# A change to a kernel

A Trainium2 kernel in Tile. Each change is traced through the code before it is run; then its result is given, and at the end why.

## The inputs

From the reference program:

~~~python
kernel_name = 'mk_adj_preln_d1_adj_256_c98efe'
def setup_inputs(seed: int = 0):
    np.random.seed(seed)
    _w = jnp.asarray
    def _rec_inputs():
        import jax
        import jax.numpy as jnp
        _gk = jax.random.key(seed)
        x = 7.22e-05 + 1 * jax.random.normal(jax.random.fold_in(_gk, 1), (32, 512, 256), jnp.float32)
        _w = (1.0 + jnp.arange(512, dtype=jnp.float32)) ** -0.5
        _w = _w / _w.mean()
        _pij = jnp.clip(0.0625 * _w[:, None] * _w[None, :], 0.0, 1.0)
        _a = jax.random.uniform(jax.random.fold_in(_gk, 2), (32, 512, 512)) < _pij
        _a = jnp.logical_or(_a, jnp.swapaxes(_a, -1, -2))
        _a = jnp.logical_or(_a, jnp.eye(512, dtype=bool))
        _af = _a.astype(jnp.float32)
        adj = _af
        return x, adj
    x, adj = _rec_inputs()
    def _L0_gnn_setup():
        import jax, jax.numpy as jnp
        import numpy as np
        from jax import lax
        DIM = 256
        EPS = 1e-05
        def _bn(h, g, b, m, v):
            scale = g / jnp.sqrt(v + EPS)
            return h * scale[None, :, None] + (b - m * scale)[None, :, None]
        def _conv1d(h, w, pad):
            return lax.conv_general_dilated(h, w, window_strides=(1,), padding=[(pad, pad)], dimension_numbers=('NCH', 'OIH', 'NCH'))
        key = jax.random.key(seed)
        ks = jax.random.split(key, 16)
        bs, n, d = (16, 2048, DIM)
        s = 0.05
        return {'x': jax.random.normal(ks[0], (bs, n, d), jnp.float32), 'mask': jnp.ones((bs, n, n), jnp.float32), 'w_se': jax.random.normal(ks[1], (3, d), jnp.float32) * s, 'b_se': jnp.zeros((3,), jnp.float32), 'conv1_w': jax.random.normal(ks[2], (d, d, 1), jnp.float32) * s, 'bn1_g': jnp.ones((d,), jnp.float32), 'bn1_b': jnp.zeros((d,), jnp.float32), 'bn1_m': jnp.zeros((d,), jnp.float32), 'bn1_v': jnp.ones((d,), jnp.float32), 'conv2_w': jax.random.normal(ks[3], (d, d, 17), jnp.float32) * s, 'bn2_g': jnp.ones((d,), jnp.float32), 'bn2_b': jnp.zeros((d,), jnp.float32), 'bn2_m': jnp.zeros((d,), jnp.float32), 'bn2_v': jnp.ones((d,), jnp.float32), 'w_msg': jax.random.normal(ks[4], (d, d), jnp.float32) * s, 'b_msg': jnp.zeros((d,), jnp.float32), 'w_ih': jax.random.normal(ks[5], (3 * d, 2 * d), jnp.float32) * s, 'b_ih': jnp.zeros((3 * d,), jnp.float32), 'w_hh': jax.random.normal(ks[6], (3 * d, d), jnp.float32) * s, 'b_hh': jnp.zeros((3 * d,), jnp.float32)}
    _L0_gnn_all = _L0_gnn_setup()
    _L0_gnn_in = {k: v for k, v in _L0_gnn_all.items() if k in ('w_se', 'b_se', 'conv1_w', 'bn1_g', 'bn1_b', 'bn1_m', 'bn1_v', 'conv2_w', 'bn2_g', 'bn2_b', 'bn2_m', 'bn2_v', 'w_msg', 'b_msg', 'w_ih', 'b_ih', 'w_hh', 'b_hh', )}
    del _L0_gnn_all
    return {
        "x": x,
        "adj": adj,
        "L0_gnn_w_se": _L0_gnn_in["w_se"],
        "L0_gnn_b_se": _L0_gnn_in["b_se"],
        "L0_gnn_conv1_w": _L0_gnn_in["conv1_w"],
        "L0_gnn_bn1_g": _L0_gnn_in["bn1_g"],
        "L0_gnn_bn1_b": _L0_gnn_in["bn1_b"],
        "L0_gnn_bn1_m": _L0_gnn_in["bn1_m"],
        "L0_gnn_bn1_v": _L0_gnn_in["bn1_v"],
        "L0_gnn_conv2_w": _L0_gnn_in["conv2_w"],
        "L0_gnn_bn2_g": _L0_gnn_in["bn2_g"],
        "L0_gnn_bn2_b": _L0_gnn_in["bn2_b"],
        "L0_gnn_bn2_m": _L0_gnn_in["bn2_m"],
        "L0_gnn_bn2_v": _L0_gnn_in["bn2_v"],
        "L0_gnn_w_msg": _L0_gnn_in["w_msg"],
        "L0_gnn_b_msg": _L0_gnn_in["b_msg"],
        "L0_gnn_w_ih": _L0_gnn_in["w_ih"],
        "L0_gnn_b_ih": _L0_gnn_in["b_ih"],
        "L0_gnn_w_hh": _L0_gnn_in["w_hh"],
        "L0_gnn_b_hh": _L0_gnn_in["b_hh"],
    }
~~~

## The kernel

This version passes the check below. Parts that the changes do not touch are left out, as marked.

~~~python
from contextlib import ExitStack
import concourse.bass as bass
import concourse.tile as tile
from concourse import mybir
from concourse.masks import make_identity
from concourse._compat import with_exitstack
F32 = mybir.dt.float32
AF = mybir.ActivationFunctionType
ALU = mybir.AluOpType
PSUM = bass.MemoryType.PSUM
P = 128
EPS = 1e-5
TAPS = 17
PAD = 8
_VECS = [
    ("bn1_g", 2), ("bn1_b", 2), ("bn1_m", 2), ("bn1_v", 2),
    ("bn2_g", 2), ("bn2_b", 2), ("bn2_m", 2), ("bn2_v", 2),
    ("b_ih", 6), ("b_hh", 6),
]
_COL = {}
_NCOL = 0
for _n, _w in _VECS:
# ... lines 23 to 25 left out
G = 4
U = 29
Q = 18
STARTS = (0, 116, 252, 388, 523, 658, 793, 928)
NG = len(STARTS) - 1
UG = max(j - i for i, j in zip(STARTS, STARTS[1:]))
PER = (STARTS[-1] - STARTS[1]) / (NG - 1) / U
TURNED = 8
LEAD = 9
LONE = 6
ORDER = (3, 0, 4, 2, 1)
GSCALE = (0.5, -0.5, -1.0 / 6.0, 1.0 / 6.0, 1.0)
# ... lines 38 to 53 left out
):
    nc = tc.nc
    B, N, D = x.shape
    NT = N // P
    ND = D // P
    NH, NZ, RV = ND * UG, 2 * ND * UG, ND * (UG + 1)
    def sizes(g):
        nu = STARTS[g + 1] - STARTS[g]
        return nu, ND * nu, 2 * ND * nu, ND * (nu + 1)
    const = ctx.enter_context(tc.tile_pool(name="const", bufs=1))
    front = ctx.enter_context(tc.tile_pool(name="front", bufs=2))
    cv = ctx.enter_context(tc.tile_pool(name="cv", bufs=1))
    dram = ctx.enter_context(tc.tile_pool(name="dram", bufs=1, space=bass.MemoryType.DRAM))
    acc = ctx.enter_context(tc.tile_pool(name="acc", bufs=3, space=PSUM))
    gps = ctx.enter_context(tc.tile_pool(name="gps", bufs=3, space=PSUM))
    first_ctx = ExitStack()
    cps = first_ctx.enter_context(tc.tile_pool(name="cps", bufs=2, space=PSUM))
    ctx.enter_context(tc.manual_schedule())
    late = None
    now = 5.0
    LAG = 0.6
    def elements(t):
        n = 1
        for k in t.shape[1:]:
            n *= k
        return n
    class Engine:
        def __init__(self, engine, fixed, each):
            self.engine, self.fixed, self.each, self.free = engine, fixed, each, 0.0
        def behind(self, other):
            self.free = max(self.free, other.free + 0.1)
        def __getattr__(self, name):
            def issue(*tiles, **more):
                size = max(elements(t) for t in tiles if hasattr(t, "shape"))
                self.free = max(self.free, now) + self.fixed + self.each * size
                getattr(self.engine, name)(*tiles, **more)
            return issue
    dve, act = Engine(nc.vector, 0.12, 0.00108), Engine(nc.scalar, 0.16, 0.0009)
    def matmul(ps, lhsT, rhs, **more):
        nonlocal now
        now += max(0.223, 0.005 + elements(ps) / 600.0)
        nc.tensor.matmul(ps, lhsT, rhs, **more)
    def turn(ps, a):
        nonlocal now
        now += 0.11
        nc.tensor.transpose(ps, a, ident)
    def keep_warm(n):
        for _ in range(n):
            nc.tensor.transpose(unused[:, :P], ident, ident)
    def matmul_sum(ps, pairs):
        for i, (lhsT, rhs) in enumerate(pairs):
            matmul(ps, lhsT, rhs, start=(i == 0), stop=(i == len(pairs) - 1))
    def bank():
        return gps.tile([P, N], F32, name="ps_g")
    LATER = []
    def later(t, f):
        LATER.append((t, f))
        LATER.sort(key=lambda e: e[0])
    def settle():
        while LATER:
            LATER.pop(0)[1]()
    STORES = []
    def store_at(t, dst, src):
        todo = [lambda: nc.gpsimd.dma_start(dst, src)]
        def run():
            if todo:
                todo.pop()()
        STORES.append(run)
        later(t, run)
    def settle_stores():
        while STORES:
            STORES.pop(0)()
    XS, HT, HB, HR, HR_AT, HG, XN, XR = {}, {}, {}, {}, {}, {}, {}, {}
    NORMS, NORM_AT = {}, {}
    ARRIVES = (0.0, 7.0, 11.0, 13.0)
    HD = {b: dram.tile([P, ND, N], F32, name=f"hd{b}") for b in range(B)}
    XD_ = {b: dram.tile([N, D], F32, name=f"xd{b}") for b in range(TURNED, B)}
    CD = {b: dram.tile([P, ND, N], F32, name=f"cd{b}") for b in range(B)}
    ND_ = {(b, d): dram.tile([P, N], F32, name=f"nd{b}_{d}") for b in range(B) for d in range(ND)}
    begun = told = 0
    def fetch(b, xs=None):
        XS[b] = front.tile([P, NT, D], F32, name="x_sb", bufs=2) if xs is None else xs
        step = NT // 2 if b == 0 else NT
        for c in range(0, NT, step):
            nc.sync.dma_start(
                XS[b][:, c : c + step], x[b].rearrange("(c p) d -> p c d", p=P)[:, c : c + step]
            )
    def load(b, xs=None):
        if b not in XS:
            fetch(b, xs)
        NORMS[b] = norm(b)
        NORM_AT[b] = max(now + 7.0, 50.0) if b >= G else ARRIVES[b]
    def load_row(b):
        if b not in HR:
            settle_stores()
            HR[b] = front.tile([P, ND, N], F32, name="hT", bufs=2)
            nc.sync.dma_start(HR[b], HD[b])
            HR_AT[b] = now + 8.0
    def load_graph(b):
        if b < B and b not in HG and begun > b:
            settle_stores()
            HG[b] = front.tile([P, ND, N], F32, name="hTg", bufs=1)
            nc.sync.dma_start(HG[b], HD[b])
    def load_gates(b):
        if b >= B or b in HB:
            return
        settle_stores()
        HB[b] = late.tile([P, ND, N], F32, name="hTb", bufs=2)
        nc.sync.dma_start(HB[b], HD[b])
    def load_conv(b):
        if b < B and b not in XC and evacuated.get(b, 1e9) <= now:
            XC[b] = late.tile([P, ND, N], F32, name="xconv", bufs=2)
            nc.sync.dma_start(XC[b], CD[b])
            XC_AT[b] = now + 7.0
    def residual(b):
        if b not in XC or b in RES or now < XC_AT[b]:
            return
        dve.tensor_tensor(XC[b], XC[b], HB[b], op=ALU.add)
        RES[b] = 1e9
        def relu():
            act.activation(XC[b], XC[b], AF.Relu)
            RES[b] = act.free + LAG
        later(dve.free + 0.3, relu)
    def load_sums(b, d):
        if b < B and (b, d) not in XN:
            settle_stores()
            XN[b, d] = late.tile([P, N], F32, name="xnb", bufs=2)
            nc.sync.dma_start(XN[b, d], ND_[b, d])
    fetch(0)
    fetch(1)
    vec = const.tile([P, _NCOL], F32)
    nc.sync.dma_start(vec, vecs)
    w1 = const.tile([P, ND, D], F32)
    nc.sync.dma_start(w1, conv1_w)
    prep_ctx = ExitStack()
    prep = prep_ctx.enter_context(tc.tile_pool(name="prep", bufs=1))
    wraw = prep.tile([P, ND, 2, 3, 3, D], F32)
    nc.gpsimd.memset(wraw[:, :, 0, 0, 0, :], 0.0)
    wflat = wraw.rearrange("p i a b c o -> p i (a b c) o")
    wmsg = const.tile([P, ND, D + 3], F32)
    bmsg = const.tile([P, D + 3], F32)
    ident = const.tile([P, P], F32)
    make_identity(nc, ident)
    mhalf = const.tile([P, 4], F32)
    nc.gpsimd.memset(mhalf, -0.5)
    def rsqrt(dst, var):
        n = dst.shape[-1]
        t = front.tile([P, 4], F32, name="veps")
        dve.tensor_scalar(t[:, :n], var, EPS, None, op0=ALU.add)
        nc.gpsimd.tensor_tensor(dst, t[:, :n], mhalf[:, :n], op=ALU.pow)
    def bn_affine(name):
        g, bb, m, v = (vec[:, _COL[f"{name}_{k}"] : _COL[f"{name}_{k}"] + ND] for k in "gbmv")
        sc = const.tile([P, ND], F32, name=f"{name}_scale")
        sh = const.tile([P, ND], F32, name=f"{name}_shift")
        rs = front.tile([P, ND], F32, name="bn_rs")
        rsqrt(rs, v)
        dve.tensor_tensor(sc, g, rs, op=ALU.mult)
        t = front.tile([P, ND], F32, name="bn_t")
        dve.tensor_tensor(t, m, sc, op=ALU.mult)
        dve.tensor_tensor(sh, bb, t, op=ALU.subtract)
        return sc, sh
    h1 = const.tile([P, Q * RV], F32)
    def input_of(g):
        return h1[:, : Q * sizes(g)[3]].rearrange("p (q i v) -> p q i v", q=Q, i=ND)
    def zeros(g):
        at = input_of(g)
        for b in range(B + 1):
            v = U * b - STARTS[g]
            if 0 <= v <= sizes(g)[0]:
                nc.gpsimd.memset(at[:, : Q if v == sizes(g)[0] else LEAD, :, v : v + 1], 0.0)
                if v > 0:
                    nc.gpsimd.memset(at[:, Q - 1 : Q, :, v - 1 : v], 0.0)
    zeros(0)
    class Graphs:
        def __init__(self):
            self.masks, self.asked = {}, 0
            self.aug = front.tile([P, NT, 5], F32, name="aug", bufs=1)
            self.augr = front.tile([P, NT, 4, 32], F32, name="augr", bufs=1)
            self.augl = front.tile([P, NT, 32], F32, name="augl", bufs=1)
            nc.gpsimd.memset(self.aug, 1.0)
            nc.gpsimd.memset(self.augr, 0.0)
            nc.gpsimd.memset(self.augl, -1.0)
            self.left = front.tile([P, P], F32, name="left", bufs=1)
            self.right = front.tile([P, N], F32, name="right", bufs=1)
        def ask(self, more):
            for k in range(self.asked, min(self.asked + more, NT * B)):
                b, c = k // NT, k % NT
                m = self.masks[b, c] = front.tile([P, N], F32, name="m_sb", bufs=4)
# ... lines 242 to 252 left out
    def norm(b):
        xs = XS[b]
        st = front.tile([P, NT, 6], F32, name="st")
        mv = front.tile([P, NT, 2], F32, name="mv")
        rstd = front.tile([P, NT], F32, name="rstd")
        shift = front.tile([P, NT], F32, name="shift")
# ... lines 259 to 266 left out
        for c0 in range(0, NT, step):
# ... lines 268 to 272 left out
            for c in range(c0, c0 + step):
                act.activation(
                    xs[:, c, :], xs[:, c, :], AF.Identity if b < TURNED else AF.Relu,
                    bias=shift[:, c : c + 1], scale=rstd[:, c : c + 1],
                )
                if c % 2:
                    yield act.free + LAG
    def norm_some(b):
        if now < NORM_AT[b]:
            return False
        NORM_AT[b] = next(NORMS[b], NORM_AT[b])
        if NORMS[b].gi_frame is None:
            del NORMS[b]
        return True
    def norm_t(b, d):
        xn = XS[b]
        if d == 0:
            settle_stores()
            HT[b] = front.tile([P, ND, N], F32, name="hT", bufs=2)
        ps = bank()
        for c in range(NT):
            turn(ps[:, c * P : (c + 1) * P], xn[:, c, d * P : (d + 1) * P])
        act.activation(HT[b][:, d, :], ps, AF.Relu)
        if d == ND - 1:
            XS.pop(b)
            store_at(act.free + 0.4, HD[b], HT[b])
    def conv1(g, b, o):
        hT = HT[b] if g == 0 else HR[b]
        v0, at = U * b - STARTS[g], input_of(g)
        first, last = max(0, -v0), min(U, sizes(g)[0] - v0)
        n0 = Q * first - LEAD if first else 0
        n1 = Q * last + LEAD if last < U else N
        ps = bank()
        matmul_sum(
            ps[:, : n1 - n0],
            [(w1[:, i, o * P : (o + 1) * P], hT[:, i, n0:n1]) for i in range(ND)],
        )
        full = N // Q if last == U else last + 1
        parts = [
            (slice(LEAD, Q), first, full - first, Q * first),
# ... lines 313 to 320 left out
        if last == U:
# ... lines 322 to 324 left out
            )
    def fives(src, n, rv, new, again=None):
        flat = src.rearrange("p q e -> p (q e)")
        def get(k, some=n):
            return src[:, k : k + 3 * some - 2 : 3, :]
        def sub(dst, a, b):
            some = n if a < 3 else n - 1
            dve.tensor_tensor(dst[:, :some, :], get(a, some), get(b, some), op=ALU.subtract)
            if a > 2:
                at = [src[:, 3 * n - 3 + b, :], flat[:, (b - 3) * rv + 1 : (b - 2) * rv + 1]]
                dve.tensor_tensor(
                    dst[:, some, :], flat[:, (a - 3) * rv + 1 : (a - 2) * rv + 1], at[b > 2],
                    op=ALU.subtract,
                )
        def less2(dst, a, b):
            dve.scalar_tensor_tensor(dst, a, -2.0, b, op0=ALU.mult, op1=ALU.add)
        d1 = new()
# ... lines 342 to 364 left out
    def phases(name, n, rv, bufs):
        t = cv.tile([P, n * RV], F32, name=name, bufs=bufs)
        return t[:, : n * rv].rearrange("p (q e) -> p q e", e=rv)
    def operands(g):
        rv = sizes(g)[3]
        h = h1[:, : Q * rv].rearrange("p (q e) -> p q e", q=Q)
        for x1 in fives(h, 6, rv, lambda: phases("x1", 6, rv, 2), again=True):
            yield None
            if x1 is not None:
                yield from fives(x1, 2, rv, lambda: phases("x2", 2, rv, 6))
    def ends(x2, rv):
        xd = phases("xd", 2, rv, 2)
        d0 = x2[:, 0, :]
        d02 = bass.AP(d0.tensor, d0.offset, [d0.ap[0], (1, 2), (1, rv)])
        dve.tensor_tensor(
            xd, d02, x2[:, 1:2, :].to_broadcast([P, 2, rv]), op=ALU.subtract
        )
        return xd
    WD = [dram.tile([P, 3, ND, D], F32, name=f"wd{n}") for n in range(25)]
    def taps_of(get, new, inplace):
        t = new()
        dve.scalar_tensor_tensor(t, get(1), 2.0, get(0), op0=ALU.mult, op1=ALU.add)
        dve.scalar_tensor_tensor(t, get(2), 4.0, t, op0=ALU.mult, op1=ALU.add)
        yield t
        yield get(0)
        yield get(2)
        t = new()
        dve.tensor_tensor(t, get(0), get(1), op=ALU.subtract)
        dve.tensor_tensor(t, t, get(2), op=ALU.add)
        yield t
        s = t if inplace else new()
        dve.scalar_tensor_tensor(s, get(1), 2.0, t, op0=ALU.mult, op1=ALU.add)
        yield s
    WS, W_AT = [], []
    def new_w():
        return cv.tile([P, 3, ND, D], F32, name="w", bufs=3)
    def weights_first():
        outer = [
            taps_of(
                lambda k, i=i: wraw[:, i, :, :, k, :],
                lambda i=i: prep.tile([P, 2, 3, D], F32, name=f"g{i}", bufs=1),
                True,
            )
            for i in range(ND)
        ]
        for j1 in ORDER:
            g = []
            for o in outer:
                g.append(next(o))
                yield 0.0
            inner = [
                taps_of(
                    lambda k, i=i: g[i][:, :, k, :],
                    lambda i=i: prep.tile([P, 2, D], F32, name=f"gg{i}", bufs=2),
                    False,
                )
                for i in range(ND)
            ]
            for j2 in ORDER:
                gg = []
                for i in range(ND):
                    gg.append(next(inner[i]))
                    yield 0.0
                yield dve.free + 0.1
                w = new_w()
                for i in range(ND):
                    act.activation(
                        w[:, :2, i, :], gg[i], AF.Copy, scale=GSCALE[j1] * GSCALE[j2]
                    )
                nc.scalar.dma_start(WD[len(WS)][:, :2], w[:, :2])
                WS.append(w)
                W_AT.append(act.free + LAG)
                yield 0.0
    def weights_again(m):
        w = new_w()
        k = slice(1, 2) if m % 25 == LONE else slice(0, 2 if m < 50 else 3)
        nc.sync.dma_start(w[:, k], WD[m % 25][:, k])
        WS.append(w)
        W_AT.append(now + 7.0)
    thirds = set()
    def third_weight(m):
        if m in thirds or m % 25 == LONE:
            return
        thirds.add(m)
        w = WS[m]
        dve.tensor_tensor(w[:, 2], w[:, 0], w[:, 1], op=ALU.add)
        later(dve.free + 0.4, lambda: nc.gpsimd.dma_start(WD[m % 25][:, 2], w[:, 2]))
        W_AT[m] = dve.free + LAG
    SUMS = []
    summed_to = 0
    sums_at = 0.0
    read = 0
    def sum_all(to=1e9):
        nonlocal summed_to
        while SUMS and summed_to < to:
            summed_to += 1
            SUMS.pop(0)[1]()
    def summed(g):
        nonlocal read
        y = None
        _, nh, nz, _ = sizes(g)
        def columns(name, **more):
            return cv.tile([P, NZ], F32, name=name, **more)[:, :nz]
        def add(dst, a, b, op=ALU.add):
            SUMS.append((sums_at, lambda: dve.tensor_tensor(dst, a, b, op=op)))
        def onto(f, z, op=ALU.add):
            SUMS.append((
                sums_at, lambda: dve.tensor_tensor(y[:, :, f], y[:, :, f], z, op=op)
            ))
        def more(dst, a, k, b, op=ALU.add):
            SUMS.append((
                sums_at, lambda: dve.scalar_tensor_tensor(dst, a, k, b, op0=ALU.mult, op1=op)
            ))
        def both(dst, ps):
            nonlocal bank_at, sums_at
            act.activation(dst.rearrange("p (h n) -> p h n", h=2), ps, AF.Copy)
            bank_at = sums_at = act.free + LAG
        for j1 in ORDER:
            got = yield
            sum_all(read)
            n3 = columns("n", bufs=2)
            both(n3, got)
            got = yield
            sum_all()
            settle()
            z = cv.tile([P, 3 * NZ], F32, name="z")[:, : 3 * nz].rearrange("p (e n) -> p e n", e=3)
            zends = z[:, 0:3:2, :]
            both(z[:, 0, :], got)
            add(z[:, 0, :], z[:, 0, :], n3)
            got = yield
            both(z[:, 2, :], got)
# ... lines 496 to 507 left out
            if j1 == 3:
                def first(z=z):
                    nonlocal y
                    y = cv.tile([P, 9 * NZ], F32, name="y")[:, : 9 * nz].rearrange("p (e f n) -> p e f n", e=3, f=3)
                    for f in range(3):
                        later(dve.free + 0.1, lambda f=f: act.activation(
                            y[:, :, f], z, AF.Copy, scale=float(1 << f)
                        ))
                SUMS.append((None, first))
            elif j1 in (0, 4):
                onto(j1 // 2, z)
            else:
                for f in range(3):
                    onto(f, z, ALU.subtract if (f, j1) == (1, 2) else ALU.add)
        SUMS.append((sums_at, lambda: EVAC.extend(
            (dve.free + 0.3, y, g, b, o) for b in batches(g) for o in range(ND)
        )))
        yield
    EVAC, PARTS = [], []
    def batches(g):
        return range(STARTS[g] // U, (STARTS[g + 1] - 1) // U + 1)
    def evacuate():
        t, y, g, b, o = EVAC[0]
        if now < t or act.free > now + 0.3 or len(PARTS) > 2 and now < PARTS[-3]:
            return False
        EVAC.pop(0)
        nu, nh, _, _ = sizes(g)
        v0 = U * b - STARTS[g]
        first, last = max(0, -v0), min(U, nu - v0)
        c = o * nu + v0 + first
        part = late.tile([P, Q * U], F32, name="part", bufs=3)[:, : Q * (last - first)]
        act.activation(
            part.rearrange("p (u h k) -> p k h u", h=2, k=9),
            y.rearrange("p e f (h n) -> p (e f) h n", h=2)[:, :, :, c : c + last - first],
            AF.Identity, bias=bn2_sh[:, o : o + 1], scale=bn2_sc[:, o : o + 1],
        )
        act.free += 0.7
        PARTS.append(act.free + 5.0)
        n0, n1 = Q * first, min(Q * last, N)
        later(act.free + 0.4, lambda: nc.gpsimd.dma_start(CD[b][:, o, n0:n1], part[:, : n1 - n0]))
        if o == ND - 1 and last == U:
            evacuated[b] = PARTS[-1]
        return True
    AHEAD = 3
    XC, XC_AT, RES, evacuated = {}, {}, {}, {}
    X2, X_AT, XD = [], [], {}
    at_product = 0
    wide = in_product = exp_waits = False
    pair = None
    freed, made, made_at, bank_at = -1, 0, 0.0, 0.0
    def all_operands():
        for g in range(NG):
            yield from operands(g)
    xs = all_operands()
    def operand_some():
# ... lines 563 to 565 left out
        if len(X2) == 25 * (made - 1) and now < made_at:
            return False
        got = next(xs)
        if got is not None:
            X2.append(got)
            X_AT.append(dve.free + LAG)
            if len(X2) % 25 == 21:
                freed = len(X2) // 25
        return True
    prepare, prepare_at = weights_first(), 26.0
    def prepare_some():
        nonlocal prepare_at
        if len(WS) >= 25 or len(WS) >= at_product + 3 or now < prepare_at:
            return False
        prepare_at = next(prepare)
        return True
    def convolution():
        nonlocal at_product, cps, wide, in_product, pair
        def product(ps, *terms, clear=(True, True)):
            for o in range(ND):
                pairs = [
                    (w[:, k, i, o * P : (o + 1) * P], t[:, at + i * (nu + 1) : at + i * (nu + 1) + nu])
                    for k, t, at in terms
                    for i in range(ND)
                ]
                for n, (lhsT, rhs) in enumerate(pairs):
                    matmul(
                        ps[:, o * nu : (o + 1) * nu], lhsT, rhs,
                        start=(n == 0 and clear[o]), stop=(n == len(pairs) - 1),
                        skip_group_check=True,
                    )
        done = None
        def hand():
            nonlocal done, in_product
            in_product = False
            if done is not None:
                got, done = done, None
                sums.send(got)
        for g in range(NG):
            sums = summed(g)
            next(sums)
            nu, nh, nz, rv = sizes(g)
            if g == 1:
                first_ctx.close()
                cps = ctx.enter_context(tc.tile_pool(name="cps2", bufs=1, space=PSUM))
                pair = cps.tile([P, 2, N], F32, name="ps_c")
                matmul(pair[:, 1, :NH], ident, h1[:, :NH], start=True, stop=True)
                wide = True
            for n in range(25):
                at_product = m = 25 * g + n
                if n == 6:
                    yield lambda: not EVAC
                while 25 <= len(WS) < min(m + 3, 25 * NG):
                    weights_again(len(WS))
                if m == 24:
                    yield lambda: len(WS) >= 25
                if late is None and len(WS) >= 25:
                    late_pools()
                yield lambda: len(X2) > m and len(WS) > m
                if 25 <= m + 1 < 50 and W_AT[m + 1] <= now:
                    third_weight(m + 1)
                for k in (m, m + 1):
                    if 25 <= k < len(X2) and k not in XD and k % 25 != LONE:
                        XD[k] = ends(X2[k], sizes(k // 25)[3])
                        X_AT[k] = dve.free + LAG
                yield max(X_AT[m], W_AT[m], bank_at if g > 0 else 0.0)
                if exp_waits:
                    yield lambda: not exp_waits
                    yield bank_at
                if 25 <= m < 50:
                    third_weight(m)
                    yield W_AT[m]
                w, x2 = WS[m], X2[m]
                if g == 0:
                    ps = cps.tile([P, N], F32, name="ps_c")[:, :nz]
                    d0, d1, d2 = (x2[:, 0, :], 0), (x2[:, 1, :], 0), (x2[:, 0, :], 1)
                    product(ps[:, :nh], *[(0, *d0)][n == LONE :], (1, *d1))
                    hand()
                    yield now
                    product(ps[:, nh:], *[(0, *d1)][n == LONE :], (1, *d2))
                else:
                    in_product = True
                    ps = pair[:, :, :nh]
                    if n == LONE:
                        for k in range(2):
                            product(ps[:, k, :], (1, x2[:, 1 - k, :], k), clear=(True, False))
                    else:
                        product(ps[:, 0, :], (2, x2[:, 1, :], 0), clear=(True, False))
                        act.activation(ps[:, 1, :], ps[:, 0, :], AF.Copy)
                        yield act.free + LAG
                        for k in range(2):
                            product(ps[:, k, :], (k, XD[m][:, k, :], 0), clear=(False, False))
                        del XD[m]
                WS[m] = X2[m] = None
                done = ps if g > 0 else ps.rearrange("p (h n) -> p h n", h=2)
                if g > 0:
                    later(now + 0.3, hand)
                at_product = m + 1
                yield now
                if g > 0:
                    yield lambda: done is None
            hand()
    def late_pools():
        nonlocal late, wih, whh
        prep_ctx.close()
        late = ctx.enter_context(tc.tile_pool(name="late", bufs=1))
        whh = late.tile([P, ND, 3 * D], F32, name="whh")
        wih = late.tile([P, 2 * ND, 3 * D], F32, name="wih")
        nc.sync.dma_start(whh, w_hh)
        nc.sync.dma_start(wih, w_ih)
    wih = whh = None
    def messages(b, msg, c):
        ps = bank()[:, : D + 3]
        matmul_sum(ps, [(HG[b][:, i, c * P : (c + 1) * P], wmsg[:, i, :]) for i in range(ND)])
        dve.tensor_tensor(msg[:, c, :], ps[:, :D], bmsg[:, :D], op=ALU.add)
        dve.tensor_tensor(gr.aug[:, c, :3], ps[:, D:], bmsg[:, D:], op=ALU.add)
        if c % 2:
            m = msg[:, c - 1 : c + 1, :]
            later(dve.free + 0.3, lambda: act.activation(m, m, AF.Relu))
    def factors():
        aug, augl = gr.aug, gr.augl
        sq = front.tile([P, NT, 3], F32, name="sq")
        dve.tensor_tensor(sq, aug[:, :, :3], aug[:, :, :3], op=ALU.mult)
        dve.tensor_reduce(aug[:, :, 4:5], sq, axis=mybir.AxisListType.X, op=ALU.add)
        dve.tensor_scalar(augl[:, :, :3], aug[:, :, :3], 2.0, None, op0=ALU.mult)
        dve.tensor_scalar(augl[:, :, 3:4], aug[:, :, 4:5], -1.0, None, op0=ALU.mult)
        dve.tensor_copy(
            gr.augr[:, :, :, :5], aug[:, :, None, :].to_broadcast([P, NT, 4, 5])
        )
    def factors_t():
        settle_stores()
        ps = bank()
        turn(ps[:, :P], gr.augl.rearrange("p c k -> p (c k)"))
        act.activation(gr.left, ps[:, :P], AF.Copy)
        ps = bank()
        for c in range(NT):
            turn(ps[:, c * P : (c + 1) * P], gr.augr[:, c].rearrange("p r k -> p (r k)"))
        act.activation(gr.right, ps, AF.Copy)
    def kernel_exp(at):
        nonlocal now, bank_at, exp_waits
        exp_waits = False
        if not wide:
            extra = acc.tile([P, N], F32, name="ps_acc")
        else:
            extra = pair[:, 1, :]
        pss = [extra, bank(), bank(), bank()]
        for c in range(NT):
            k = slice(32 * c, 32 * c + 5)
            nc.tensor.matmul(
                pss[c], gr.left[k, :], gr.right[k, :], start=True, stop=True,
                tile_position=(32 * c, 0),
            )
# ... lines 718 to 720 left out
    def masked(b, at, c):
        if (b, c) not in gr.masks:
            gr.ask(NT * b + c + 1 - gr.asked)
        if b < TURNED:
            m, ps = gr.masks.pop((b, c)), bank()
            for k in range(NT):
                turn(ps[:, k * P : (k + 1) * P], m[:, k * P : (k + 1) * P])
            part = at[:, :, c * P : (c + 1) * P]
            dve.tensor_tensor(part, ps.rearrange("p (k n) -> p k n", k=NT), part, op=ALU.mult)
            gr.ask(1)
            return
# ... lines 732 to 734 left out
    def gather(b, msg, at, d):
        ps = bank()
        matmul_sum(ps, [(msg[:, c, d * P : (d + 1) * P], at[:, c, :]) for c in range(NT)])
        sums = gr.right if d == 0 else at[:, 0, :]
        act.activation(sums, ps, AF.Copy)
        store_at(act.free + 0.4, ND_[b, d], sums)
    XB = x.rearrange("b (k i) d -> b i k d", i=32)
    OB = out.rearrange("b (k i) d -> b i k d", i=32)
    def blocks(t, rows, o):
        for g in range(P // 32):
            at = o * P + 32 * g
            nc.sync.dma_start(
                t[32 * g : 32 * g + 32, :].rearrange("i (k j) -> i k j", j=32),
                rows[:, :, at : at + 32],
            )
    def load_res(b, o):
        if b < B and (b, o) not in XR:
            XR[b, o] = late.tile([P, N], F32, name="res", bufs=2)
            blocks(XR[b, o], XB[b], o)
    def begin(b):
        nonlocal begun, turning
        if b >= TURNED:
            yield lambda: b not in NORMS
            yield NORM_AT[b]
            xs = XS.pop(b)
            nc.gpsimd.dma_start(XD_[b].rearrange("(c p) d -> p c d", p=P), xs)
            yield now + 7.0
            xb = xs.rearrange("p c d -> p (c d)").rearrange("p (o n) -> p o n", o=ND)
            for o in range(ND):
                blocks(xb[:, o, :], XD_[b].rearrange("(k i) d -> i k d", i=32), o)
            yield now + 8.0
            settle_stores()
            HT[b] = front.tile([P, ND, N], F32, name="hT", bufs=2)
            turning = True
            for o in range(ND):
                dve.transpose(HT[b][:, o, :], xb[:, o, :])
                if o < ND - 1:
                    yield dve.free
            yield dve.free + 0.4
            nc.gpsimd.dma_start(HD[b], HT[b])
            begun, turning = b + 1, False
            if b + 2 < B:
                load(b + 2)
# ... lines 778 to 781 left out
        yield NORM_AT[b]
        turning = True
        for d in range(ND):
            norm_t(b, d)
# ... lines 786 to 790 left out
    def rows(g, b):
        nonlocal made, made_at
        for o in range(ND):
            conv1(g, b, o)
            if o == ND - 1 and b == batches(g)[-1]:
                made, made_at = g + 1, act.free + LAG
            yield now
        HT.pop(b, None)
    def graph(b):
# ... lines 800 to 807 left out
        msg = front.tile([P, NT, D], F32, name="msg", bufs=1)
# ... lines 809 to 818 left out
        at = front.tile([P, NT, N], F32, name="at", bufs=1)
        if in_product:
            exp_waits = True
            yield lambda: not in_product
            yield bank_at
# ... lines 824 to 834 left out
    def gates(b):
# ... lines 836 to 840 left out
        hT = HB[b]
        x_in = []
        def cols(o, g):
            return slice(g * D + o * P, g * D + (o + 1) * P)
        def products(ps, o, g, ks, then=None, of=None, clear=True):
            sources = ((whh, 0), (wih, 0), (wih, ND))
            of = of or ks
# ... lines 848 to 861 left out
        def mix_next(r, ps_n, z, o, s):
            act.activation(
                r[:, s], ps_n[:, s], AF.Tanh,
                bias=vec[:, _COL["b_ih"] + 2 * ND + o : _COL["b_ih"] + 2 * ND + o + 1],
            )
            later(act.free + 0.3, lambda: mix_last(r, z, o, s))
        def mix_last(r, z, o, s):
            load_res(b, o)
            y = XR[b, o]
            if is_last(o):
                dve.tensor_tensor(z[:, s], z[:, s], r[:, s], op=ALU.mult)
                dve.transpose(r[:, s], z[:, s])
                dve.tensor_tensor(y[:, s], r[:, s], y[:, s], op=ALU.add)
                later(dve.free + 0.4, lambda: store(y, o, s))
                return
            t = late.tile([P, N], F32, name="o_sb")
            dve.tensor_tensor(t, hT[:, o, :], r, op=ALU.subtract)
            dve.scalar_tensor_tensor(t, z, 1.0, t, op0=ALU.add, op1=ALU.mult)
            dve.scalar_tensor_tensor(r, t, 0.5, r, op0=ALU.mult, op1=ALU.add)
            later(dve.free, lambda: leave(r, t, y, o))
        def leave(r, t, y, o):
            dve.transpose(t, r)
            dve.tensor_tensor(y, t, y, op=ALU.add)
            later(dve.free + 0.4, lambda: store(y, o, slice(0, N)))
        def is_last(o):
            return b == B - 1 and o == ND - 1
        def mix_ahead(z, o):
            load_res(b, o)
            y = XR[b, o]
            zh, turned = (late.tile([P, Q * U], F32, name="part", bufs=3)[:, :N] for _ in range(2))
            dve.scalar_tensor_tensor(zh, z, 1.0, hT[:, o, :], op0=ALU.add, op1=ALU.mult)
            dve.tensor_scalar(z, z, -0.5, 0.5, op0=ALU.mult, op1=ALU.add)
            dve.transpose(turned, zh)
            dve.scalar_tensor_tensor(y, turned, 0.5, y, op0=ALU.mult, op1=ALU.add)
        def store(y, o, s):
            for g in range(P // 32):
                at = slice(32 * g, 32 * g + 32)
                queue = nc.gpsimd if s.stop - s.start == N else nc.scalar if g % 2 else nc.sync
                queue.dma_start(
                    OB[b][:, s.start // 32 : s.stop // 32, o * P + 32 * g : o * P + 32 * g + 32],
                    y[at, s].rearrange("i (k j) -> i k j", j=32),
                )
            if s.stop == N:
                del XR[b, o]
                later(now + 12.0, lambda: load_res(b + 1, o))
        for o in range(ND):
            r = z = None
            def reset():
                nonlocal r
                settle()
                if b == 0:
                    load_res(b, o)
                r = late.tile([P, N], F32, name="r", bufs=2)
                act.activation(r, ps_r, AF.Tanh, bias=brz[:, o : o + 1], scale=0.5)
            def hidden_half(ps_h, s=slice(0, N)):
                act.activation(
                    ps_h[:, s], ps_h[:, s], AF.Identity, bias=bn[:, o : o + 1], scale=0.5
                )
            halves = []
            hidden_at = 0.0
            def reset_hidden():
                nonlocal hidden_at
                while halves:
                    ps, s = halves.pop(0)
                    dve.scalar_tensor_tensor(
                        ps[:, s], r[:, s], 1.0, ps[:, s], op0=ALU.add, op1=ALU.mult
                    )
                    hidden_at = dve.free + 0.3
            def reset_later(ps_h, s=slice(0, N)):
                halves.append((ps_h, s))
                later(act.free + 0.3, reset_hidden)
            def update():
                nonlocal z
                z = late.tile([P, N], F32, name="z")
                act.activation(
                    z, ps_z, AF.Tanh, bias=brz[:, ND + o : ND + o + 1], scale=0.5
                )
            def mix(ps_n, s=slice(0, N)):
                later(now + 0.3, lambda r=r, z=z, o=o: mix_next(r, ps_n, z, o, s))
            ps_r = acc.tile([P, N], F32, name="ps_acc")
            ps_h = None
            yield from products(ps_r, o, 0, (0,), of=(0, 2))
            if o == 0:
                ps_h = acc.tile([P, N], F32, name="ps_acc")
# ... lines 946 to 957 left out
            if ps_h is None and not is_last(o):
                ps_h = acc.tile([P, N], F32, name="ps_acc")
# ... lines 960 to 962 left out
            else:
                parts = []
                for s in (slice(0, N - P), slice(N - P, N)):
                    ps = acc.tile([P, N], F32, name="ps_acc")
# ... lines 967 to 975 left out
            ps_z = acc.tile([P, N], F32, name="ps_acc")
# ... lines 977 to 1000 left out
    def sum_some():
        if not SUMS:
            return False
        if EVAC if SUMS[0][0] is None else SUMS[0][0] > max(now, dve.free) + 0.1:
            return False
        sum_all(summed_to + 1)
        return True
    def norm_ahead():
        for b in list(NORMS)[:2]:
            if (b < G or told >= b - 3) and norm_some(b):
                return True
        return False
    def background():
        nonlocal turn_of
        if norm_ahead():
            return True
        near = at_product + 2
        first = [(len(WS), prepare_some), (len(X2), operand_some)]
        for n, some in sorted(first, key=lambda e: e[0]):
            if n < near and some():
                return True
        if sum_some():
            return True
        for m in range(max(25, at_product), min(len(WS), 50)):
            if m not in thirds and m % 25 != LONE and W_AT[m] <= now:
                third_weight(m)
                return True
        for _ in range(3):
            turn_of += 1
            if (operand_some, norm_ahead, prepare_some)[turn_of % 3]():
                return True
        return False
    def fill():
        while LATER and LATER[0][0] <= now:
            LATER.pop(0)[1]()
        if EVAC:
            evacuate()
        while dve.free < now + 1.5 and background():
            pass
    def all_graphs():
        for b in range(B):
            yield from graph(b)
    def all_begins():
        for b in range(G, B):
            yield lambda: b in XS and not rows_wait
            yield from begin(b)
    rows_wait = turning = False
    def all_rows():
        nonlocal rows_wait
# ... lines 1050 to 1053 left out
        for g in range(1, NG):
            for b in batches(g):
# ... lines 1056 to 1058 left out
                if b == batches(g)[0]:
                    zeros(g)
                rows_wait = True
                load_row(b)
                if b + 1 in batches(g) and b + 1 < begun:
# ... lines 1064 to 1066 left out
                del HR[b]
                rows_wait = b + 1 in HR
    def all_gates():
        yield lambda: late is not None
        for b in range(B):
            yield from gates(b)
# ... lines 1073 to 1082 left out
    unused, waits = acc.tile([P, N], F32, name="ps_acc"), 0
# ... lines 1084 to 1090 left out
    bn2_sc, bn2_sh = bn_affine("bn2")
    brz = const.tile([P, 2 * ND], F32)
# ... lines 1093 to 1097 left out
    bn = const.tile([P, ND], F32)
# ... lines 1099 to 1103 left out
    spare = cv.tile([P, 9 * NZ], F32, name="y")
    for b in (2, 3):
        at = (b - 2) * NT * D
# ... lines 1107 to 1115 left out
    while streams:
        names = [k for k in streams if hold[k] is None or hold[k]()]
        able = [k for k in names if ready[k] <= now]
        if not able:
            now += 0.25
            assert now < 1e4
            waits += 1
            if waits > 2 and not HB:
                keep_warm(2)
            fill()
# ... lines 1126 to 1141 left out
_OUT = ((32, 512, 256), "float32")
_L = "L0_gnn_"
def _rows(a):
    import numpy as _np
    a = _np.asarray(a)
    return _np.ascontiguousarray(a.reshape((-1, P) + a.shape[1:]).swapaxes(0, 1))
def kernel(**inputs):
# ... lines 1149 to 1170 left out
    for name, a in sent.items():
        a = _np.ascontiguousarray(a)
        arrays[f"in_{name}_dram"] = a
        args.append(nc.dram_tensor(f"in_{name}_dram", a.shape, _mybir.dt.from_np(a.dtype), kind="ExternalInput").ap())
    shape, dtype = _OUT
    args.append(nc.dram_tensor("out_0_dram", shape, _mybir.dt.from_np(_np.dtype(dtype)), kind="ExternalOutput").ap())
# ... lines 1177 to 1181 left out
~~~

## The check

Each version is built for the chip and then run in the instruction-level simulator with its race detector on. The run must end, and the outputs must be finite and agree with the reference within bounds. A version can fail by a data race, a semaphore race, a deadlock, NaN or inf, wrong values, a read of memory that it has not written, or a refusal by the build. The simulator fills memory that was never written with NaN and refuses most reads of bytes that still belong to an earlier tile. Tile gives a tile its slot at its first write; tiles of one tag take their slots in the order in which the code first writes them, while other ready work may be reordered; a deadlock over slots is found when the kernel is built. The race detector takes semaphore waits and drains, with what follows from them, as order. Queue order serves between TensorE's matmuls and transposes, except in the row-tile case below; on another engine it does not order a compute instruction's write after an earlier compute instruction's read, whatever the distance. It also counts as data races, when nothing orders them, two engines on one PSUM bank and 32-partition quadrant, reads included; two matmuls from different row tiles of one tiling mode into one bank and quadrant; and two Pool instructions in which different Q7 cores both read or both write the same 16 partitions, the cores being counted from each operand's start partition. A wait on an engine's compute instruction covers its earlier compute instructions. Most reads of SBUF or PSUM bytes last written under another tensor's name are refused, padding included.

## Change 1, to the kernel above

~~~diff
--- before.py
+++ after.py
@@ -146,7 +146,7 @@
     def load_row(b):
         if b not in HR:
             settle_stores()
-            HR[b] = front.tile([P, ND, N], F32, name="hT", bufs=2)
+            HR[b] = front.tile([P, ND, N], F32, name="hR", bufs=2)
             nc.sync.dma_start(HR[b], HD[b])
             HR_AT[b] = now + 8.0
     def load_graph(b):
@@ -288,7 +288,10 @@
         xn = XS[b]
         if d == 0:
             settle_stores()
-            HT[b] = front.tile([P, ND, N], F32, name="hT", bufs=2)
+            HT[b] = (
+                front.tile([P, ND, N], F32, name="hR", bufs=2) if b < G
+                else front.tile([P, ND, N], F32, name="hT", bufs=1)
+            )
         ps = bank()
         for c in range(NT):
             turn(ps[:, c * P : (c + 1) * P], xn[:, c, d * P : (d + 1) * P])
@@ -397,7 +400,9 @@
         yield s
     WS, W_AT = [], []
     def new_w():
-        return cv.tile([P, 3, ND, D], F32, name="w", bufs=3)
+        return [cv.tile([P, 2, ND, D], F32, name="w", bufs=3), None]
+    def new_third():
+        return cv.tile([P, ND, D], F32, name="w3", bufs=2)
     def weights_first():
         outer = [
             taps_of(
@@ -429,16 +434,21 @@
                 w = new_w()
                 for i in range(ND):
                     act.activation(
-                        w[:, :2, i, :], gg[i], AF.Copy, scale=GSCALE[j1] * GSCALE[j2]
+                        w[0][:, :, i, :], gg[i], AF.Copy, scale=GSCALE[j1] * GSCALE[j2]
                     )
-                nc.scalar.dma_start(WD[len(WS)][:, :2], w[:, :2])
+                nc.scalar.dma_start(WD[len(WS)][:, :2], w[0])
                 WS.append(w)
                 W_AT.append(act.free + LAG)
                 yield 0.0
     def weights_again(m):
         w = new_w()
-        k = slice(1, 2) if m % 25 == LONE else slice(0, 2 if m < 50 else 3)
-        nc.sync.dma_start(w[:, k], WD[m % 25][:, k])
+        if m % 25 == LONE:
+            nc.sync.dma_start(w[0][:, 1], WD[m % 25][:, 1])
+        else:
+            if m >= 50:
+                w[1] = new_third()
+                nc.sync.dma_start(w[1], WD[m % 25][:, 2])
+            nc.sync.dma_start(w[0], WD[m % 25][:, :2])
         WS.append(w)
         W_AT.append(now + 7.0)
     thirds = set()
@@ -447,8 +457,9 @@
             return
         thirds.add(m)
         w = WS[m]
-        dve.tensor_tensor(w[:, 2], w[:, 0], w[:, 1], op=ALU.add)
-        later(dve.free + 0.4, lambda: nc.gpsimd.dma_start(WD[m % 25][:, 2], w[:, 2]))
+        w[1] = new_third()
+        dve.tensor_tensor(w[1], w[0][:, 0], w[0][:, 1], op=ALU.add)
+        later(dve.free + 0.4, lambda: nc.gpsimd.dma_start(WD[m % 25][:, 2], w[1]))
         W_AT[m] = dve.free + LAG
     SUMS = []
     summed_to = 0
@@ -477,8 +488,15 @@
             ))
         def both(dst, ps):
             nonlocal bank_at, sums_at
-            act.activation(dst.rearrange("p (h n) -> p h n", h=2), ps, AF.Copy)
-            bank_at = sums_at = act.free + LAG
+            if len(ps) == 1:
+                act.activation(dst, ps[0], AF.Copy)
+            else:
+                for k, half in enumerate(ps):
+                    n = half.shape[-1]
+                    act.activation(dst[:, k * n : (k + 1) * n], half, AF.Copy)
+                    if k == 0:
+                        bank_at = act.free + LAG
+            sums_at = act.free + LAG
         for j1 in ORDER:
             got = yield
             sum_all(read)
@@ -528,17 +546,32 @@
         return range(STARTS[g] // U, (STARTS[g + 1] - 1) // U + 1)
     def evacuate():
         t, y, g, b, o = EVAC[0]
-        if now < t or act.free > now + 0.3 or len(PARTS) > 2 and now < PARTS[-3]:
+        if now < t or act.free > now + 0.3 or len(PARTS) > 1 and now < PARTS[-2]:
             return False
         EVAC.pop(0)
         nu, nh, _, _ = sizes(g)
         v0 = U * b - STARTS[g]
         first, last = max(0, -v0), min(U, nu - v0)
         c = o * nu + v0 + first
-        part = late.tile([P, Q * U], F32, name="part", bufs=3)[:, : Q * (last - first)]
+        ys = y.rearrange("p e f (h n) -> p (e f) h n", h=2)
+        if g == 0 and b < 2:
+            if o == 0:
+                XC[b] = late.tile([P, ND, N], F32, name="xconv", bufs=2)
+            full = N // Q
+            for dst, src in (
+                (XC[b][:, o, : Q * full].rearrange("p (u h k) -> p k h u", h=2, k=9), ys[:, :, :, c : c + full]),
+                (XC[b][:, o, Q * full :], ys[:, : N - Q * full, 0, c + full]),
+            ):
+                act.activation(
+                    dst, src, AF.Identity, bias=bn2_sh[:, o : o + 1], scale=bn2_sc[:, o : o + 1]
+                )
+            if o == ND - 1:
+                evacuated[b] = XC_AT[b] = act.free + 0.7 + LAG
+            return True
+        part = late.tile([P, Q * U], F32, name="part", bufs=2)[:, : Q * (last - first)]
         act.activation(
             part.rearrange("p (u h k) -> p k h u", h=2, k=9),
-            y.rearrange("p e f (h n) -> p (e f) h n", h=2)[:, :, :, c : c + last - first],
+            ys[:, :, :, c : c + last - first],
             AF.Identity, bias=bn2_sh[:, o : o + 1], scale=bn2_sc[:, o : o + 1],
         )
         act.free += 0.7
@@ -584,7 +617,7 @@
         def product(ps, *terms, clear=(True, True)):
             for o in range(ND):
                 pairs = [
-                    (w[:, k, i, o * P : (o + 1) * P], t[:, at + i * (nu + 1) : at + i * (nu + 1) + nu])
+                    ((w[1] if k == 2 else w[0][:, k])[:, i, o * P : (o + 1) * P], t[:, at + i * (nu + 1) : at + i * (nu + 1) + nu])
                     for k, t, at in terms
                     for i in range(ND)
                 ]
@@ -608,8 +641,8 @@
             if g == 1:
                 first_ctx.close()
                 cps = ctx.enter_context(tc.tile_pool(name="cps2", bufs=1, space=PSUM))
-                pair = cps.tile([P, 2, N], F32, name="ps_c")
-                matmul(pair[:, 1, :NH], ident, h1[:, :NH], start=True, stop=True)
+                pair = [cps.tile([P, N], F32, name=f"ps_c{k}") for k in range(2)]
+                matmul(pair[1][:, :NH], ident, h1[:, :NH], start=True, stop=True)
                 wide = True
             for n in range(25):
                 at_product = m = 25 * g + n
@@ -645,19 +678,19 @@
                     product(ps[:, nh:], *[(0, *d1)][n == LONE :], (1, *d2))
                 else:
                     in_product = True
-                    ps = pair[:, :, :nh]
+                    ps = [bank_[:, :nh] for bank_ in pair]
                     if n == LONE:
                         for k in range(2):
-                            product(ps[:, k, :], (1, x2[:, 1 - k, :], k), clear=(True, False))
+                            product(ps[k], (1, x2[:, 1 - k, :], k), clear=(True, False))
                     else:
-                        product(ps[:, 0, :], (2, x2[:, 1, :], 0), clear=(True, False))
-                        act.activation(ps[:, 1, :], ps[:, 0, :], AF.Copy)
+                        product(ps[0], (2, x2[:, 1, :], 0), clear=(True, False))
+                        act.activation(ps[1], ps[0], AF.Copy)
                         yield act.free + LAG
                         for k in range(2):
-                            product(ps[:, k, :], (k, XD[m][:, k, :], 0), clear=(False, False))
+                            product(ps[k], (k, XD[m][:, k, :], 0), clear=(False, False))
                         del XD[m]
                 WS[m] = X2[m] = None
-                done = ps if g > 0 else ps.rearrange("p (h n) -> p h n", h=2)
+                done = ps if g > 0 else [ps]
                 if g > 0:
                     later(now + 0.3, hand)
                 at_product = m + 1
@@ -707,7 +740,7 @@
         if not wide:
             extra = acc.tile([P, N], F32, name="ps_acc")
         else:
-            extra = pair[:, 1, :]
+            extra = pair[1]
         pss = [extra, bank(), bank(), bank()]
         for c in range(NT):
             k = slice(32 * c, 32 * c + 5)
@@ -764,7 +797,7 @@
                 blocks(xb[:, o, :], XD_[b].rearrange("(k i) d -> i k d", i=32), o)
             yield now + 8.0
             settle_stores()
-            HT[b] = front.tile([P, ND, N], F32, name="hT", bufs=2)
+            HT[b] = front.tile([P, ND, N], F32, name="hT", bufs=1)
             turning = True
             for o in range(ND):
                 dve.transpose(HT[b][:, o, :], xb[:, o, :])
@@ -888,7 +921,7 @@
         def mix_ahead(z, o):
             load_res(b, o)
             y = XR[b, o]
-            zh, turned = (late.tile([P, Q * U], F32, name="part", bufs=3)[:, :N] for _ in range(2))
+            zh, turned = (late.tile([P, Q * U], F32, name="part", bufs=2)[:, :N] for _ in range(2))
             dve.scalar_tensor_tensor(zh, z, 1.0, hT[:, o, :], op0=ALU.add, op1=ALU.mult)
             dve.tensor_scalar(z, z, -0.5, 0.5, op0=ALU.mult, op1=ALU.add)
             dve.transpose(turned, zh)
@@ -1021,7 +1054,7 @@
                 return True
         if sum_some():
             return True
-        for m in range(max(25, at_product), min(len(WS), 50)):
+        for m in range(max(25, at_product), min(len(WS), 50, at_product + 2)):
             if m not in thirds and m % 25 != LONE and W_AT[m] <= now:
                 third_weight(m)
                 return True
~~~

### Trace

1. The diff, hunk by hunk.
- `load_row`: tag `hT` becomes `hR`, bufs 2.
- `norm_t` and `begin`: for `b < G` the tile uses `hR`; otherwise it uses `hT`, now bufs 1.
- `new_w`: `w` shrinks to two thirds (bufs 3), and `w3` [P, ND, D] is new (bufs 2).
- `weights_first`, `weights_again`, `third_weight` and `product` index `w[0]` or `w[1]`.
- `both` takes a list of PSUM pieces.
- `evacuate`: `part` bufs 3 becomes 2, the guard becomes `PARTS[-2]`, and batches 0 and 1 go straight to `XC`.
- `pair` becomes two tiles, `ps_c0` and `ps_c1`; `kernel_exp` takes `pair[1]`.
- `mix_ahead`: `part` bufs 2. `background`: the thirds range is capped at `at_product + 2`.

2. Does SBUF still fit? `hT` was 2x4096; `hR` plus `hT` is 12288, so +4096. `w` was 3x6144=18432; it is now 3x4096 + 2x2048=16384, so -2048. The base grows by 2048. Visible tiles rounded to 32 B: const about 25792, front about 50976, cv about 77696, together 154464. Prep is 36864+12288+8192=57344, giving 211808. Late is about 55424 with two `part` slots, giving 209888. The usable size is about 208 KiB (224-16), about 212,800 B. The visible total leaves about 1,000 B; unseen small tiles could matter, but nothing printed overflows.

3. PSUM: 3+3+2 banks before `first_ctx.close()`, then 3+3+1+1. Eight banks each time, so it fits.

4. Does accumulation in `pair[1]` still hold? `matmul(pair[1][:, :NH], ident, ...)` sets the bits on 272 columns, and nh is at most 272. ScalarE writes `ps[1]` from `ps[0]`, and products with `clear=(False, False)` add. The Trainium skill's PSUM page says ScalarE writes leave the bits alone and a matmul adds where they are set. The LONE product clears with its first group and writes both column ranges, which sets them again. `kernel_exp` writes the full bank with start=True. Each half sat in its own bank before too, so this closes.

5. `both` for g=0: `[ps]` has length 1, `dst` is [P, nz], `ps` is [P, 232*2]; equal. For g>0, `n = half.shape[-1]` = 272 and `dst[:, 272:544]` is the second half. `bank_at` now covers only the first read, but it is a timing estimate; Tile's dependency orders the next write of `ps_c1` after the copy.

6. `evacuate` direct path, b=0, o=0: nu=116, first=0, last=29, c=0, full=28. The first piece fills 504 columns. The tail is 8 columns, from k=0..7, h=0, unit 28. In the layout `(u h k)` columns 504..511 are exactly h=0, k=0..7. For b=1, c=29: units 29..56 and 57. Values agree, and all 512 columns are written.

7. Can `residual` see `XC[b]` without `XC_AT[b]`? `XC[b]` is set at o=0 and `XC_AT[b]` only at o=1, while `residual` evaluates `now < XC_AT[b]`. A call between would raise KeyError. The callers in `gates` are left out, so this stays possible, not shown.

8. `part` with two slots: evacuation n reuses the slot of n-2. `now < PARTS[-2]` holds it back until 5 after that copy, and its store was put in LATER at +0.4, which `fill` pops first. `mix_ahead` takes both slots. Its caller is left out; if it serves `is_last`, batch 31 has its convolution loaded by then, so all stores were issued. No printed line gives a clash.

9. `hT` with one slot: for b>=4, `HT[b]` is read by its store to `HD[b]`. `norm_t` and `begin` both call `settle_stores()` before the next tile, and `begin` for turned batches emits its store directly. `HT` for b<4 shares `hR` with later rows as it shared `hT` before. This closes.

10. How many `w3` tiles are live for m in 25..49? The cap allows `at_product` and `at_product + 1`. After product m, `at_product = m + 1`, so the third of m+2 may take m's slot. Product m is emitted, and m's store in LATER precedes `W_AT[m]` by 0.2. Two slots suffice on this path.

11. How many for m>=50? At the top of loop m, `while 25 <= len(WS) < min(m + 3, 25 * NG): weights_again(len(WS))` brings WS to index m+2. Loop 52: `weights_again(54)` calls `new_third()` and emits `nc.sync.dma_start(w[1], WD[4][:, 2])`. Live then are w3 of 52 (product 52 not emitted), of 53, and the new one of 54. That is three tiles for `bufs=2`. The `w` tag has three slots, and product 51 has freed the third; `w3` has no such slot.

12. Is w3 of 52 really unread at that point? Its reader is `product(ps[0], (2, x2[:, 1, :], 0), ...)`, emitted later in the same iteration, after the yields for X2, W_AT and `bank_at`. So the first write of w3 54 precedes the last read of w3 52 in the code, under `tc.manual_schedule()`. If instructions are placed in written order, the slot cannot be released before the DMA needs it, and the build finds the slot deadlock. This repeats for nearly every m>=50 except around LONE.

13. Could per-engine waiting save it? The sync DMA of w3 m+2 would then wait for product m, with everything later on sync behind it. While the convolution waits in `yield lambda: len(X2) > m` or for `X_AT[m]`, other streams may emit `load_row` on sync and `conv1` on TensorE ahead of product m. Then conv1 waits for HR, HR waits behind the w3 DMA, and that DMA waits for product m behind conv1: a cycle. At a group start X2 itself needs conv1. Whether the window grows past HR_AT's 8 depends on left-out lines of `all_rows` and `operand_some`.

14. The crossing at m=48: `weights_again(50)` emits w3 of 50. Live are 48, 50 and perhaps 49. If the third of 49 was already made, the overrun starts here; if not, `third_weight(49)` needs 48's slot while product 48 is unemitted. The overrun therefore begins at m=48.

15. Other operands: `WD[...][:, 2]` is [P, ND, D], matching `w3`. LONE reads only `w[0][:, 1]`, which is loaded. The ScalarE copies and DMAs stay legal.

16. Weighing: values, banks and visible space close. The `w3` tag has two slots while the prefetch distance asks for three before the oldest is read. That makes a slot deadlock, found at build, the expected first failure. The KeyError of step 7 and the narrow space are weaker possibilities. Some chance of passing remains if the builder lets TensorE run on while the DMA waits.

Verdict before the run: it deadlocks (chance of passing: 27 in 100).

### Result

The version deadlocked.

~~~text
DeadlockException: Deadlock detected!
Tile w3_5755 (needed by I-5756, InstDMACopy from kernel.py::450) is waiting for a slot of tag 'w3' (without tag= or offset=, a tile's tag is its name) of pool 'cv' (bufs=2); all of that tag's slots are held by w3_5620, w3_5691.
If the tiles on a line above must be live at the same time, raise bufs= for their tag or give some of them another tag.
  line 1210, in kernel: with _tile.TileContext(nc) as tc:
~~~

## Trying a fix

Steps 11 and 12 found it: `w3_5755` is the third weight asked for two products ahead by `weights_again`, while `w3_5620` and `w3_5691` still await products not yet emitted, so both slots (`bufs=2`) are held. A repair must ask one product ahead; a third slot costs 2048 B against step 2's about 1,000.

~~~diff
--- before.py
+++ after.py
@@ -446,10 +446,14 @@
             nc.sync.dma_start(w[0][:, 1], WD[m % 25][:, 1])
         else:
-            if m >= 50:
-                w[1] = new_third()
-                nc.sync.dma_start(w[1], WD[m % 25][:, 2])
             nc.sync.dma_start(w[0], WD[m % 25][:, :2])
         WS.append(w)
         W_AT.append(now + 7.0)
+    def third_again(m):
+        if m % 25 == LONE:
+            return
+        w = WS[m]
+        w[1] = new_third()
+        nc.sync.dma_start(w[1], WD[m % 25][:, 2])
+        W_AT[m] = max(W_AT[m], now + 3.5)
     thirds = set()
     def third_weight(m):
@@ -651,4 +655,6 @@
                 while 25 <= len(WS) < min(m + 3, 25 * NG):
                     weights_again(len(WS))
+                if 50 <= m + 1 < 25 * NG:
+                    third_again(m + 1)
                 if m == 24:
                     yield lambda: len(WS) >= 25
~~~

At the top of loop m product m-1 is emitted, so the third of m+1 joins only that of m: two tiles for two slots, also at m=49, where the thirds of 49 and 50 are the pair. No SBUF is added. The estimate in `W_AT` changes the emission order slightly. The main risks are a fault the deadlock hid, such as the narrow SBUF total or another halved tag, and a left-out line that relies on timing. Chance of passing: 77 in 100.

The patched version passed the check.

The run confirms that two `w3` slots suffice with the third asked for one product ahead; it was not run on a chip. The patch cures the fault for the check and gives up only the reload of the third two products ahead. "A repair must ask one product ahead" is too strict: loading it just before its own product would also do. Step 2's figure of about 1,000 B counts visible tiles only, so the lack of room for a third slot was not tested.

## Why change 1 failed

A tile's first write waits until a slot of its tag is free, and a slot is free only after its holder's last reader; here, under `tc.manual_schedule()`, that reader comes later in the code than the write that waits, and likely behind work on TensorE that waits for loads behind that write on sync, as in step 13. The wait is in the message, the order in the code. Before the change all three parts of a weight shared one `w` tile with three slots, enough for the indices m to m+2 that the prefetch keeps live.

On a chip. The build stops while the instructions are being ordered, so no program exists and nothing reaches a chip.

The trace in hindsight. Step 11 decided it, and its count holds; step 12's written order needs a cycle such as step 13's besides, since `tc.manual_schedule()` orders each engine by itself.

Step 14 is false in "The overrun therefore begins at m=48": if third 49 is not made before product 48, it begins at m=49, where the thirds of 49, 50 and 51 meet before product 49.

Step 5 is false in "For g>0, `n = half.shape[-1]` = 272": groups 3 to 6 have 135 units, so 270.

Step 13's cycle rested on left-out lines and is not shown. Step 7's possible KeyError, with `XC[b]` set before `XC_AT[b]`, remains in the patched version; the run did not meet it. The deadlock shows that the products which would free the held slots were not reached, but the message does not say which cycle of waits held them back, whether that of step 13 or another.

To carry over. When a tile is split into parts with separate tags and slot counts, count for each part how many indices the prefetch first writes before the oldest index's last reader is emitted, including at the switch from computed to reloaded parts.
